# A change to a kernel

A Trainium2 kernel in raw Bass. Each change is traced through the code before it is run; then its result is given, and at the end why.

## The inputs

From the reference program:

~~~python
kernel_name = 'mk_adj_preln_d2_adj_r2_84d26c'
_drawn_inputs = setup_inputs
def setup_inputs(seed: int=0):
    np.random.seed(seed)
    _w = jnp.asarray
    def _rec_inputs():
        import jax
        import jax.numpy as jnp
        _gk = jax.random.key(seed)
        x = -0.0005207 + 1.001 * jax.random.normal(jax.random.fold_in(_gk, 1), (4096, 128), jnp.float32)
        _a = jax.random.bernoulli(jax.random.fold_in(_gk, 2), 0.00195312, (4096, 4096))
        _a = jnp.logical_or(_a, jnp.swapaxes(_a, -1, -2))
        _a = jnp.logical_or(_a, jnp.eye(4096, dtype=bool))
        adj = _a.astype(jnp.int32)
        return (x, adj)
    x, adj = _rec_inputs()
    def _L0_gnn_setup():
        import math
        import jax, jax.numpy as jnp
        import numpy as np
        N = 4096
        F_IN = 128
        F_OUT = 128
        key = jax.random.key(seed)
        ks = jax.random.split(key, 9)
        s = 1.0 / math.sqrt(F_IN)
        return {'x': jax.random.normal(ks[0], (N, F_IN), dtype=jnp.float32), 'adj': jax.random.randint(ks[1], (N, N), 0, 2, dtype=jnp.int32), 'Wq': jax.random.uniform(ks[2], (F_OUT, F_IN), jnp.float32, -s, s), 'bq': jax.random.uniform(ks[3], (F_OUT,), jnp.float32, -s, s), 'Wk': jax.random.uniform(ks[4], (F_OUT, F_IN), jnp.float32, -s, s), 'bk': jax.random.uniform(ks[5], (F_OUT,), jnp.float32, -s, s), 'Wv': jax.random.uniform(ks[6], (F_OUT, F_IN), jnp.float32, -s, s), 'bv': jax.random.uniform(ks[7], (F_OUT,), jnp.float32, -s, s)}
    _L0_gnn_all = _L0_gnn_setup()
    _L0_gnn_in = {k: v for k, v in _L0_gnn_all.items() if k in ('Wq', 'bq', 'Wk', 'bk', 'Wv', 'bv')}
    del _L0_gnn_all
    def _L1_gnn_setup():
        import jax, jax.numpy as jnp
        import numpy as np
        NEG_INF = -9000000000000000.0
        key = jax.random.key(seed)
        k1, k2, k3, k4 = jax.random.split(key, 4)
        N, F = (4096, 128)
        node = jax.random.normal(k1, (N, F), dtype=jnp.float32)
        adj = jax.random.randint(k2, (N, N), 0, 2, dtype=jnp.int32)
        W = jax.random.normal(k3, (F, F), dtype=jnp.float32) * (1.0 / np.sqrt(F))
        a = jax.random.normal(k4, (2 * F, 1), dtype=jnp.float32) * (1.0 / np.sqrt(F))
        return {'node': node, 'adj': adj, 'W': W, 'a': a}
    _L1_gnn_all = _L1_gnn_setup()
    _L1_gnn_in = {k: v for k, v in _L1_gnn_all.items() if k in ('W', 'a')}
    del _L1_gnn_all
    return {'x': x, 'adj': adj, 'L0_gnn_Wq': _L0_gnn_in['Wq'], 'L0_gnn_bq': _L0_gnn_in['bq'], 'L0_gnn_Wk': _L0_gnn_in['Wk'], 'L0_gnn_bk': _L0_gnn_in['bk'], 'L0_gnn_Wv': _L0_gnn_in['Wv'], 'L0_gnn_bv': _L0_gnn_in['bv'], 'L1_gnn_W': _L1_gnn_in['W'], 'L1_gnn_a': _L1_gnn_in['a']}
def setup_inputs(seed=0):
    import zlib
    import numpy as np
    out = dict(_drawn_inputs(seed))
    spreads = {}
    factors = {'L0_gnn_Wq': 5.81, 'L0_gnn_bq': 8.0, 'L0_gnn_Wk': 5.347, 'L0_gnn_bk': 8.0}
    for name, (base, spread) in spreads.items():
        noise = np.random.default_rng([zlib.crc32(name.encode()), seed]).standard_normal(out[name].shape)
        drawn = base * np.exp(spread * noise) if base else spread * noise
        out[name] = jnp.asarray(drawn.astype(out[name].dtype))
    for name, factor in factors.items():
        out[name] = (out[name] * factor).astype(out[name].dtype)
    return out
~~~

## The kernel

This version passes the check below. Parts that the changes do not touch are left out, as marked.

~~~python
from contextlib import ExitStack
import concourse.bass as bass
from concourse import mybir
DT = mybir.dt
F32, F32R, BF16, FP8, I32, U32, U16, U8 = DT.float32, DT.float32r, DT.bfloat16, DT.float8e4, DT.int32, DT.uint32, DT.uint16, DT.uint8
ALU = mybir.AluOpType
ACT = mybir.ActivationFunctionType
AX = mybir.AxisListType
N = 4096
D = 128
T = N // D
NC = T // 4
PART = 1024
# ... lines 14 to 21 left out
class Steps:
    def __init__(self, eng, sem, base=0):
        self.eng, self.sem, self.base, self.n = eng, sem, base, 0
    def mark(self, ins):
        self.n += 1
        ins.then_inc(self.sem, 1)
    def wait(self):
        self.eng.wait_ge(self.sem, self.base + self.n)
    def do(self, ins):
        self.mark(ins)
        self.wait()
def wait(eng, sem, value):
    if not isinstance(value, int) or value > 0:
        eng.wait_ge(sem, value)
# ... lines 36 to 39 left out
def norm_and_project(nc, tag, ident, eps, x_sb, stats, xc, hT, hooks, jobs, job_sems, x_in=None):
    def sem(name):
        return ctx.enter_context(nc.semaphore(f"{tag}_{name}"))
# ... lines 43 to 45 left out
    with ExitStack() as ctx:
        var_ready, root_ready, inverse_ready, h_ready = (
            sem(n) for n in ("var_ready", "root_ready", "inverse_ready", "h_ready"))
        transposed, hT_ready = sem("transposed"), sem("hT_ready")
        product, (high_out, product_read) = sem("product"), job_sems
        own = sem("vector_steps")
# ... lines 52 to 64 left out
        def _(act):
            hook("scalar", act)
            def roots(c):
                act.wait_ge(var_ready, c + 1)
                cs = slice(4 * c, 4 * c + 4) if x_in else slice(0, T)
# ... lines 70 to 74 left out
            def normalise(c):
                act.wait_ge(inverse_ready, c + 1)
                for t in range(4 * c, 4 * c + 4):
                    last = nc.scalar.activation(xc[:, t, :], x_sb[:, t, :], ACT.Identity, bias=shift[:, t:t + 1],
                                                scale=rstd[:, t:t + 1])
                last.then_inc(h_ready, 1)
            roots(0)
            hook("scalar_early")
            if x_in:
                normalise(0)
                roots(1)
                normalise(1)
                roots(2)
            hT_out(0)
            for c in range(NC):
                if x_in and c + 2 < NC:
                    normalise(c + 2)
# ... lines 92 to 102 left out
        def _(dve):
            steps = Steps(dve, own)
            hook("vector", dve, steps)
            def moments_of(c):
                dve.wait_ge(x_in[c], 16)
                for t in range(4 * c, 4 * c + 4):
                    last = nc.vector.bn_stats(bn[:, t, :], x_sb[:, t, :])
                steps.do(last)
                for t in range(4 * c, 4 * c + 4):
                    last = nc.vector.bn_aggr(moments[:, t, :], bn[:, t, :])
                last.then_inc(var_ready, 1)
            def all_moments():
# ... lines 115 to 117 left out
                nc.vector.tensor_tensor(mean, mean_e, mean_o, ALU.add)
                steps.do(nc.vector.tensor_tensor(var, m2_e, m2_o, ALU.add))
                nc.vector.scalar_tensor_tensor(out=root[:], in0=rstd[:], scalar=0.25, in1=rstd[:], op0=ALU.mult, op1=ALU.mult)
                steps.do(nc.vector.tensor_scalar(mean, mean, 0.5, None, ALU.mult))
                nc.vector.scalar_tensor_tensor(out=var, in0=var, scalar=1.0 / D, in1=root[:],
                                               op0=ALU.mult, op1=ALU.add).then_inc(var_ready, 1)
            def inverse(c):
                dve.wait_ge(root_ready, c + 1)
                cs = slice(4 * c, 4 * c + 4) if x_in else slice(0, T)
                steps.do(nc.vector.reciprocal(rstd[:, cs], root[:, cs]))
                if x_in:
                    nc.vector.scalar_tensor_tensor(out=shift[:, cs], in0=moments[:, cs, 0], scalar=-1.0, in1=rstd[:, cs],
                                                   op0=ALU.mult, op1=ALU.mult).then_inc(inverse_ready, 1)
            def normalise(c):
                for t in range(4 * c, 4 * c + 4):
                    last = nc.vector.tensor_scalar(xc[:, t, :], x_sb[:, t, :], moments[:, t, 0:1], rstd[:, t:t + 1],
                                                   ALU.subtract, ALU.mult)
                last.then_inc(h_ready, 1)
            if x_in:
                for c in range(2):
                    moments_of(c)
                    inverse(c)
                moments_of(2)
                hook("vector_early", dve, steps)
                inverse(2)
            else:
                all_moments()
                inverse(0)
                normalise(0)
                normalise(1)
            for c in range(NC):
                if x_in and c + 3 < NC:
                    moments_of(c + 3)
                if not x_in and c + 2 < NC:
                    normalise(c + 2)
# ... lines 153 to 184 left out
def build(nc, x, adj, wq, bq, wk, bk, wv, bv, w1, a1, out):
# ... lines 186 to 189 left out
    with ExitStack() as whole:
        def sb(ctx, name, shape, dt):
            return ctx.enter_context(nc.sbuf_tensor(name, shape, dt))
        def pb(ctx, name, shape, dt=F32):
            return ctx.enter_context(nc.psum_tensor(name, shape, dt))
        def sem(name):
            return whole.enter_context(nc.semaphore(name))
        ident = sb(whole, "ident", [D, D], F32)
        ones = sb(whole, "ones", [D, D], F32)
        eps = sb(whole, "eps", [D, 1], F32)
        w_next = sb(whole, "w_next", [D, D], F32)
        wa = sb(whole, "wa", [D, 2], F32)
        wa_rep = sb(whole, "wa_rep", [D, D], F32)
        bv_rep = sb(whole, "bv_rep", [D, D], F32)
        x_sb = sb(whole, "x_sb", [D, T, D], F32)
        stats = dict(bn=sb(whole, "bn", [D, T, 6], F32), moments=sb(whole, "moments", [D, T, 2], F32),
                     root=sb(whole, "root", [D, T], F32), rstd=sb(whole, "rstd", [D, T], F32), shift=sb(whole, "shift", [D, T], F32))
# ... lines 207 to 216 stand in the diff
        adj_in = [sem("adj_in_even"), sem("adj_in_odd")]
        words_in = [sem("words_in_even"), sem("words_in_odd")]
        def use_table(n, function):
            nc.scalar.activation(table_gate[:, n:n + 1], eps[:], function)
        with ExitStack() as first:
            k_hi = sb(first, "k_hi", [D, N], F32R)
            k_lo = sb(first, "k_lo", [D, N], F32R)
            q_hi = sb(first, "q_hi", [D, N], F32)
            q_lo = sb(first, "q_lo", [D, N], F32)
            v_parts = sb(first, "v_parts", [D, T, 2, D], BF16)
            adj_sb = [sb(first, f"adj_sb{i}", [D, N], I32) for i in range(2)]
            with ExitStack() as c1:
                xc = sb(c1, "xc", [D, T, D], F32)
# ... lines 230 to 235 left out
                pw = pb(c1, "pw", [D, 512])
# ... lines 237 to 261 left out
                def copy_turned(dve, steps):
                    dve.wait_ge(vectors_in, 16 * len(vectors))
                    nc.vector.tensor_scalar(bias[:, 2:3], bias[:, 0:1], float(D) ** -0.5, None, ALU.mult)
                    dve.wait_ge(turn_done, 1)
                    nc.vector.tensor_scalar(turned[0][:], pw[:, 0:D], float(D) ** -0.5, None, ALU.mult).then_inc(turn_read, 1)
# ... lines 267 to 280 left out
                def copy_extras(dve, steps):
                    dve.wait_ge(extras_done, 1)
                    steps.do(nc.vector.tensor_copy(wa[:], pw[:, 0:2]))
                    nc.vector.tensor_copy(bv_rep[:], pw[:, D:2 * D])
                    nc.vector.tensor_scalar(wa_rep[:], ident[:], 0.0, wa[:, 0:1], ALU.mult, ALU.add)
# ... lines 286 to 293 left out
                def q_low(ps, c):
                    return nc.vector.scalar_tensor_tensor(out=q_lo[:, cols(c)], in0=ps[:], scalar=bias[:, 2:3],
                                                          in1=q_hi[:, cols(c)], op0=ALU.add, op1=ALU.subtract)
# ... lines 297 to 300 left out
                def k_low(ps, c):
                    return nc.vector.scalar_tensor_tensor(out=k_lo[:, cols(c)], in0=ps[:], scalar=bias[:, 1:2],
                                                          in1=k_hi[:, cols(c)].bitcast(F32), op0=ALU.add, op1=ALU.subtract)
# ... lines 304 to 308 left out
                def v_high(ps, c):
                    return nc.scalar.activation(v_parts[:, 4 * c:4 * c + 4, 0, :], by_tile(ps), ACT.Copy)
                def v_low(ps, c):
                    return nc.vector.tensor_tensor(v_parts[:, 4 * c:4 * c + 4, 1, :], by_tile(ps),
                                                   v_parts[:, 4 * c:4 * c + 4, 0, :], ALU.subtract)
                norm_and_project(nc, "first", ident, eps, x_sb, stats, xc, hT,
                                 dict(sync=load_x, gpsimd=constants, scalar=load_weights, vector_early=copy_turned,
                                      tensor=constants_in, tensor_early=turn_weights, tensor_end=extras,
                                      vector_end=copy_extras),
                                 [(q_product, q_high, q_low), (k_product, k_high, k_low), (v_product, v_high, v_low)],
                                 (sem("first_high_out"), sem("first_product_read")), x_in)
            mask_ready = sem("mask_ready")
            q_ready, s_ready, masked = sem("q_strip_ready"), sem("scores_ready"), sem("scores_masked")
            max_ready, exp_done, low_ready = sem("max_ready"), sem("exp_done"), sem("pT_low_ready")
# ... lines 323 to 333 stand in the diff
                pT_high = [sb(c2, f"pT_high{i}", [D, 512], BF16) for i in range(4)]
                pT_low = [sb(c2, f"pT_low{i}", [D, 512], BF16) for i in range(4)]
                q_strip = [sb(c2, f"q_strip{i}", [D, 2, D], F32R) for i in range(2)]
                acc_sb = sb(c2, "acc_sb", [D, 2, D], F32)
                att = sb(c2, "att", [D, D], F32)
                att_pos = sb(c2, "att_pos", [D, D], F32)
                att_neg = sb(c2, "att_neg", [D, D], F32)
                att_exp = sb(c2, "att_exp", [D, D], F32)
                ps_s = [pb(c2, f"ps_s{i}", [D, PART]) for i in range(2)]
                ps_t = [pb(c2, f"ps_t{i}", [D, 512]) for i in range(3)]
                ps_a = pb(c2, "ps_acc", [D, 2, D])
                mask_bytes = [sb(c2, f"mask_bytes{i}", [D, N], U8) for i in range(2)]
                block = c2.enter_context(nc.Block())
                def all_periods(eng, period):
                    for b in range(4):
                        period(0, b, 2)
                    with eng.Fori(1, NC - 1) as c:
                        for b in range(4):
# ... lines 352 to 355 left out
                def _(sp):
                    def load(c, b):
                        wait(sp, bytes_ready, 4 * c + b - 1)
# ... lines 359 to 372 left out
                    for b in range(2):
                        sp.wait_ge(m_stored[b], 16 * T // 2)
                @block.gpsimd
                def _(pool):
                    nc.gpsimd.memset(pool_gate[:, 0:1], 0.0).then_inc(gate_ready, 1)
                    pool.wait_ge(gate_ready, 1)
                    def make_bytes(c, b):
                        s = 4 * c + b
                        pool.wait_ge(adj_in[b % 2], 32 * c + 16 * (b // 2 + 1))
                        if not (isinstance(c, int) and s < 2):
                            pool.wait_ge(m_stored[b % 2], 16 * (s // 2) if isinstance(s, int) else 32 * c + 16 * (b // 2))
                        if not isinstance(s, int):
                            nc.gpsimd.tensor_tensor(pool_gate[:, 1 + b:2 + b], pool_gate[:, 0:1], pool_gate[:, 0:1], ALU.add)
                        nc.gpsimd.tensor_scalar(mask_bytes[b % 2][:], adj_sb[b % 2][:], 1.0, 0.0, ALU.min, ALU.max).then_inc(bytes_ready, 1)
                    def make_mask(c, b):
                        s = 4 * c + b
                        pool.wait_ge(bytes_ready, s + 1)
                        if not (isinstance(c, int) and s < 2):
                            pool.wait_ge(masked, 4 * (s - 2) + 4)
                        if not isinstance(s, int):
                            nc.gpsimd.tensor_tensor(pool_gate[:, 1 + b:2 + b], pool_gate[:, 0:1], pool_gate[:, 0:1], ALU.add)
# ... lines 394 to 399 stand in the diff
                        steps.do(nc.gpsimd.tensor_tensor(att_exp[:], att_exp[:], ones[:], ALU.subtract))
                        steps.do(nc.gpsimd.tensor_tensor(att_exp[:], att_exp[:], att_pos[:], ALU.add))
                        xs = x_sb[:, s, :] if isinstance(s, int) else x_sb[:, bass.ds(s, 1), :].rearrange("p o f -> p (o f)")
                        nc.gpsimd.tensor_tensor(xs, xs, att_exp[:], ALU.add).then_inc(epi_done, 1)
# ... lines 404 to 406 left out
                            make_mask(0, b)
                    def period(c, b, ahead):
                        last = isinstance(c, int) and c == NC - 1
                        if not (isinstance(c, int) and 4 * c + b < 2):
# ... lines 411 to 420 stand in the diff
                    def copy_q(t, par):
                        src = bass.ds(t * D, D) if not isinstance(t, int) else slice(t * D, t * D + D)
                        nc.scalar.activation(q_strip[par][:, 0, :], q_hi[:, src], ACT.Copy).then_inc(q_ready, 1)
                        nc.scalar.activation(q_strip[par][:, 1, :], q_lo[:, src], ACT.Copy).then_inc(q_ready, 1)
# ... lines 425 to 427 left out
                        sc = scores[bn % 2][:, PART * k:PART * k + PART]
                        nc.scalar.activation(sc, sc, ACT.Exp, bias=neg_max[:, bn:bn + 1],
                                             accum_out=row_sum[:, bn, k:k + 1]).then_inc(exp_done, 1)
                    def copy_pT(s, j):
# ... lines 432 to 441 stand in the diff
                        nc.scalar.activation(att_neg[:], att[:], ACT.Relu, scale=-1.0).then_inc(att_cut, 1)
                        nc.scalar.activation(att_pos[:], att[:], ACT.Relu)
                        act.wait_ge(att_cut, s + 1)
                        nc.scalar.activation(att_exp[:], att_neg[:], ACT.Exp, scale=-1.0).then_inc(att_exp_ready, 1)
                    copy_q(0, 0)
                    copy_q(1, 1)
                    for k in range(NP):
                        exps(0, 0, k)
                    def period(c, b, ahead):
# ... lines 451 to 462 stand in the diff
                            exps(s + 1, bn, 0)
                            exps(s + 1, bn, 1)
                        copy_pT(s, 4)
                        copy_pT(s, 5)
                        if ahead:
                            exps(s + 1, bn, 2)
                        copy_pT(s, 6)
                        if ahead:
                            exps(s + 1, bn, 3)
                        copy_pT(s, 7)
# ... lines 473 to 479 stand in the diff
                def _(dve):
                    def add_mask(n, bn, ks):
                        if ks[0] == 0:
                            dve.wait_ge(mask_ready, n + 1)
                        for k in ks:
                            wait(dve, t_done, 8 * (n - 2) + 2 * k + 2)
                            dve.wait_ge(s_ready, 4 * n + k + 1)
                            nc.vector.memset(gate[:, NP * bn + k:NP * bn + k + 1], 0.0)
                            part = slice(PART * k, PART * k + PART)
                            nc.vector.tensor_tensor_reduce(
                                out=scores[bn % 2][:, part], in0=ps_s[k % 2][:], in1=mask[bn % 2][:, part], scale=1.0,
                                scalar=LOWEST, op0=ALU.add, op1=ALU.max, accum_out=row_max[:, bn, k:k + 1]).then_inc(masked, 1)
                    def find_max(n, bn):
                        dve.wait_ge(masked, 4 * n + 4)
                        nc.vector.tensor_reduce(out=neg_max[:, bn:bn + 1], in_=row_max[:, bn, :], axis=AX.X,
                                                op=ALU.max, negate=True).then_inc(max_ready, 1)
                    def low_part(s, j):
# ... lines 497 to 512 stand in the diff
                        if not isinstance(s, int):
                            xs, bn = (m.rearrange("p o f -> p (o f)") for m in (xs, bn))
                        nc.vector.bn_stats(bn, xs)
                    add_mask(0, 0, (0, 1, 2, 3))
                    find_max(0, 0)
                    add_mask(1, 1, (0, 1))
# ... lines 519 to 524 stand in the diff
                        low_part(s, 1)
                        if ahead:
                            add_mask(s + 1, bn, (3,))
# ... lines 528 to 535 stand in the diff
                        low_part(s, 5)
                        low_part(s, 6)
# ... lines 538 to 550 stand in the diff
                        if k == 0:
                            pe.wait_ge(q_ready, 2 * n + 2)
                        wait(pe, masked, 4 * n + k - 1)
                        q = q_strip[bn % 2]
                        for h in range(2):
# ... lines 556 to 561 left out
                    def transpose(s, b, j):
                        if j % 2 == 0:
                            pe.wait_ge(exp_done, 4 * s + j // 2 + 1)
                        wait(pe, low_ready, 8 * s + (j - 2 if j >= 3 else (-1, 0, -2)[j]))
                        for i in range(4):
                            col = 512 * j + D * i
                            last = nc.tensor.transpose(ps_t[j % 3][:, D * i:D * i + D], scores[b % 2][:, col:col + D], ident[:])
                        last.then_inc(t_done, 1)
                    def times_v(s, j):
                        pe.wait_ge(low_ready, 8 * s + j + 1)
                        if j == 0:
                            wait(pe, acc_out, s)
                        for i in range(4):
                            part = slice(D * i, D * i + D)
                            t = 4 * j + i
                            nc.tensor.matmul(ps_a[:], pT_high[j % 4][:, part], v_parts[:, t, :, :], start=(t == 0), stop=False)
                            last = nc.tensor.matmul(ps_a[:, 0, :], pT_low[j % 4][:, part], v_parts[:, t, 0, :], start=False,
                                                    stop=(t == T - 1))
                        last.then_inc(pv_done, 1)
                    for k in range(NP):
                        make_scores(0, 0, k)
                    make_scores(1, 1, 0)
# ... lines 584 to 593 stand in the diff
                        times_v(s, 0)
                        transpose(s, b, 3)
                        times_v(s, 1)
                        if ahead == 2:
                            make_scores(s + 2, (b + 2) % 4, 0)
                        transpose(s, b, 4)
                        times_v(s, 2)
                        transpose(s, b, 5)
                        times_v(s, 3)
                        transpose(s, b, 6)
                        times_v(s, 4)
# ... lines 605 to 613 stand in the diff
            neg_s2 = sb(second, "neg_s2", [D, T], F32)
            s1_row = sb(second, "s1_row", [D, N], F32)
            v1 = [sb(second, f"v1_{i}", [D, T, D + 1], F32) for i in range(2)]
            h_sum = sb(second, "h_sum", [D, D], F32)
            top = sb(second, "top", [D, 2], F32)
# ... lines 619 to 628 left out
            def compare_bytes(par, src, t):
                return nc.vector.tensor_scalar(by_key_tile(lower[par], t, U8), src.rearrange("p (s i) -> p s i", s=4),
                                               neg_s2[:, t:t + 1], 128.0, ALU.is_lt, ALU.mult)
# ... lines 632 to 644 left out
            signs_ready, scaled_ready, lower_ready, parts_ready = (
                sem("signs_ready"), sem("mask_scaled"), sem("lower_part_ready"), sem("mask_cut"))
            with ExitStack() as c3:
# ... lines 648 to 651 left out
                pw2 = pb(c3, "pw2", [D, 512])
                high_out, product_read = sem("second_high_out"), sem("second_product_read")
                top_ready, top_t, top_d, top_b = sem("top_ready"), sem("top_turned"), sem("top_diag_ready"), sem("top_spread")
# ... lines 655 to 667 left out
                def s_weights(ps, c):
                    s2 = ps[:, 1:8:2]
                    nc.scalar.activation(v1[0][:, 4 * c:4 * c + 4, D], s2, ACT.Exp)
                    nc.scalar.activation(v1[1][:, 4 * c:4 * c + 4, D], s2, ACT.Exp, scale=LEAK)
                    return nc.scalar.activation(s_col[:, 4 * c:4 * c + 4, :], ps[:, 0:8].rearrange("p (t k) -> p t k", k=2), ACT.Copy)
                def weigh(ps, c):
                    nc.vector.tensor_scalar(neg_s2[:, 4 * c:4 * c + 4], s_col[:, 4 * c:4 * c + 4, 1], -1.0, None, ALU.mult)
                    for i in range(2):
                        w = v1[i][:, 4 * c:4 * c + 4, D]
                        last = nc.vector.scalar_tensor_tensor(out=v1[i][:, 4 * c:4 * c + 4, 0:D], in0=chunk(h_sb, c), scalar=0.0,
                                                              in1=w.unsqueeze(2).to_broadcast([D, 4, D]),
                                                              op0=ALU.max, op1=ALU.mult)
# ... lines 680 to 682 left out
                def s1_copy(ps, c):
                    return nc.scalar.activation(s1_row[:, 512 * c:512 * c + 512], ps[:], ACT.Copy)
# ... lines 685 to 705 left out
                def hw_add(ps, c):
                    return nc.vector.tensor_tensor(chunk(x_sb, c), chunk(x_sb, c), ps[:].rearrange("p (t f) -> p t f", f=D), ALU.add)
                def find_top(dve, steps):
# ... lines 709 to 711 left out
                    steps.mark(nc.vector.tensor_reduce(out=hT_total[:], in_=hT_sum[:], axis=AX.X, op=ALU.add))
                    nc.vector.tensor_reduce(out=top[:, 0:1], in_=s_col[:, :, 1], axis=AX.X, op=ALU.max)
                    steps.do(nc.vector.tensor_reduce(out=top[:, 1:2], in_=s_col[:], axis=AX.XY, op=ALU.max,
                                                     apply_absolute_value=True))
                    nc.vector.tensor_scalar(hT_diag[:], ident[:], hT_total[:], None, ALU.mult).then_inc(top_ready, 1)
# ... lines 717 to 723 left out
                    steps.do(nc.vector.tensor_reduce(out=top_turned[:], in_=pw2[0:2, 0:D], axis=AX.X, op=ALU.max))
                    nc.vector.tensor_scalar(top_diag[:], ident[0:2, 0:2], top_turned[:], None, ALU.mult).then_inc(top_d, 1)
# ... lines 726 to 728 left out
                    steps.do(nc.vector.tensor_copy(top[:], pw2[:, 0:2]))
                    steps.do(nc.vector.tensor_scalar(flag[:], top[:, 1:2], SAFE, None, ALU.is_le))
# ... lines 731 to 741 left out
            prep_exp, ac_ready = sem("prep_exponents"), sem("ac_ready")
            row_copied, strip_done = sem("row_copied"), sem("strip_summed")
            sums_out, epi2, stored = sem("sums_out"), sem("result_ready"), [sem("even_results_stored"), sem("odd_results_stored")]
            own2 = sem("second_vector_steps")
            g_adj, g_mask, g_max, g_exp, g_split = (sem(f"g_{n}") for n in ("adj_in", "mask_ready", "max", "exp", "split"))
            g_t, g_pT, g_pv, g_acc, g_out, g_stored = (
                sem(f"g_{n}") for n in ("transposed", "pT_ready", "pv_done", "acc_out", "out_ready", "stored"))
            g_own, g_high, g_diag, g_spread = sem("g_vector_steps"), sem("g_h_high"), sem("g_s2_diag"), sem("g_s2_spread")
            g_s2 = sem("g_s2_row_ready")
            with ExitStack() as c4:
                ac = sb(c4, "ac", [D, 2, T], F32)
                scalar_gate = sb(c4, "scalar_gate", [D, 2], F32)
                z_top = sb(c4, "z_top", [D, T], F32)
# ... lines 755 to 757 left out
                both = sb(c4, "both", [D, D + 1], F32)
# ... lines 759 to 763 left out
                ps_x = [[pb(c4, f"ps_x{i}{k}", [D, D + 1, 2]) for k in range(2)] for i in range(2)]
                ps_t = [pb(c4, f"g_ps_t{i}", [D, 512]) for i in range(2)]
                ps_a = pb(c4, "g_ps_acc", [D, 2, D])
# ... lines 767 to 776 left out
                def tile_of(m, s):
                    return m[:, s, :] if isinstance(s, int) else m[:, bass.ds(s, 1), :].rearrange("p o f -> p (o f)")
# ... lines 779 to 791 left out
                def _(sp):
                    def fast(sp):
# ... lines 794 to 808 left out
                        for b in range(2):
                            sp.wait_ge(stored[b], 16 * T // 2)
                    def general(sp):
                        def strip(c, b):
                            s = 4 * c + b
                            wait(sp, g_mask, s)
# ... lines 815 to 822 left out
                        sp.wait_ge(g_stored, 16 * T)
                    choose(sp, fast, general)
                @block.vector
                def _(dve):
                    def fast(dve):
                        steps = Steps(dve, own2)
                        s1 = s_col[:, :, 0]
                        steps.do(nc.vector.tensor_scalar(z_top[:], s1, top[:, 0:1], None, ALU.add))
                        steps.do(nc.vector.scalar_tensor_tensor(out=z_top[:], in0=z_top[:], scalar=LEAK, in1=z_top[:],
                                                                op0=ALU.mult, op1=ALU.max))
                        nc.vector.tensor_tensor(ac[:, 0, :], s1, z_top[:], ALU.subtract)
                        nc.vector.scalar_tensor_tensor(out=ac[:, 1, :], in0=s1, scalar=LEAK, in1=z_top[:],
                                                       op0=ALU.mult, op1=ALU.subtract).then_inc(prep_exp, 1)
                        first_steps = steps.n
                        def cut(g, par, b):
                            s = 4 * g + b
                            if b == 0:
                                dve.wait_ge(words_in[par], 64 * (g // 2 + 1) if isinstance(g, int) else 32 * g + (64 if par == 0 else 32))
# ... lines 841 to 849 left out
                        def result(g, par, b):
# ... lines 851 to 854 left out
                            steps.do(nc.vector.tensor_tensor(total[:], x4[:, 0], x4[:, 1], ALU.add))
                            steps.do(nc.vector.tensor_tensor(both[:], total[:, :, 0], total[:, :, 1], ALU.add))
                            steps.do(nc.vector.tensor_scalar(empty[:], both[:, D:D + 1], 0.0, None, ALU.is_equal))
                            steps.mark(nc.vector.scalar_tensor_tensor(out=numer[:], in0=h_sum[:], scalar=empty[:], in1=both[:, 0:D],
                                                                      op0=ALU.mult, op1=ALU.add))
                            steps.do(nc.vector.scalar_tensor_tensor(out=denom[:], in0=empty[:], scalar=float(N), in1=both[:, D:D + 1],
                                                                    op0=ALU.mult, op1=ALU.add))
                            steps.do(nc.vector.reciprocal(recip[:], denom[:]))
                            assert steps.n == F_STEPS
                            wait(dve, stored[b % 2], 32 * g + 16 * (b // 2))
                            nc.vector.scalar_tensor_tensor(out=res[b % 2][:], in0=numer[:], scalar=recip[:], in1=tile_of(x_sb, s),
                                                           op0=ALU.mult, op1=ALU.add).then_inc(epi2, 1)
# ... lines 867 to 886 left out
                    def general(dve):
# ... lines 888 to 890 left out
                        for c in range(NC + 1):
                            if c < NC:
                                wait(dve, g_spread, c - 1)
                                for b in range(4):
                                    last = nc.vector.tensor_scalar(pT_g[c % 2][:, D * b:D * b + D], ident[:],
                                                                   s_col[:, 4 * c + b, 1:2], None, ALU.mult)
# ... lines 897 to 902 left out
                        def strip(s):
# ... lines 904 to 906 left out
                            nc.vector.tensor_scalar(mask_g.rearrange("p (g k w) -> p g k w", w=D, k=2), src,
                                                    0.0, NEG, ALU.is_le, ALU.mult).then_inc(g_mask, 1)
                            wait(dve, g_t, 8 * s)
                            s1 = s_col[:, s, 0:1] if isinstance(s, int) else s_col[:, bass.ds(s, 1), 0]
                            steps.do(nc.vector.tensor_scalar(scores, s2_row[:], s1, None, ALU.add))
                            steps.do(nc.vector.scalar_tensor_tensor(out=scores, in0=scores, scalar=LEAK, in1=scores,
                                                                    op0=ALU.mult, op1=ALU.max))
                            dve.wait_ge(g_mask, s + 1)
                            nc.vector.memset(gate[:, 0:1], 0.0)
                            for k in range(NP):
                                part = slice(PART * k, PART * k + PART)
                                ins = nc.vector.tensor_tensor_reduce(
                                    out=scores[:, part], in0=scores[:, part], in1=mask_g[:, part], scale=1.0, scalar=LOWEST,
                                    op0=ALU.add, op1=ALU.max, accum_out=row_max[:, 0, k:k + 1])
                            steps.do(ins)
# ... lines 922 to 925 left out
                            steps.do(nc.vector.reciprocal(inv_sum[:, 1:2], row_sum[:, 0, 0:1]))
                            dve.wait_ge(g_acc, s + 1)
                            wait(dve, g_stored, 16 * s)
                            steps.do(nc.vector.tensor_tensor(numer[:], acc_g[:, 0], acc_g[:, 1], ALU.add))
                            nc.vector.scalar_tensor_tensor(out=res[0][:], in0=numer[:], scalar=inv_sum[:, 1:2], in1=tile_of(x_sb, s),
                                                           op0=ALU.mult, op1=ALU.add).then_inc(g_out, 1)
                            assert steps.n == G_STEPS
                        strip(0)
                        with dve.Fori(1, T) as s:
# ... lines 935 to 937 left out
                def _(act):
                    def fast(act):
# ... lines 940 to 942 left out
                        def copy_sums(g, par, b):
                            s = 4 * g + b
                            act.wait_ge(strip_done, s + 1)
                            wait(act, epi2, s - 7)
                            for k in range(2):
                                w = ac[:, k, s:s + 1] if isinstance(s, int) else ac[:, k, bass.ds(s, 1)]
                                last = nc.scalar.activation(sums[4 * par + b][:, k], ps_x[b % 2][k][:], ACT.Copy, scale=w)
                            last.then_inc(sums_out, 1)
                        def body(g, par, more=True):
                            if more:
                                act.wait_ge(signs_ready, g + 1)
                                src = (slice(512 * (g + 1), 512 * (g + 2)) if isinstance(g, int) else bass.ds(g * 512 + 512, 512))
                                nc.scalar.activation(s1_block[:], s1_row[:, src], ACT.Copy).then_inc(row_copied, 1)
                                act.wait_ge(row_copied, g + 1)
                                wait(act, strip_done, 4 * g)
# ... lines 958 to 972 left out
                    def general(act):
                        nc.scalar.activation(h_parts[:, :, 0, :], h_sb[:], ACT.Relu).then_inc(g_high, 1)
                        def strip(s):
# ... lines 976 to 978 left out
                            for j in range(NC):
                                act.wait_ge(g_t, 8 * s + j + 1)
                                wait(act, g_pv, 8 * s + j - 1)
                                nc.scalar.activation(pT_g[j % 2], ps_t[j % 2][:], ACT.Copy).then_inc(g_pT, 1)
                            act.wait_ge(g_pv, 8 * s + 8)
                            wait(act, g_out, s)
                            nc.scalar.activation(acc_g, ps_a[:], ACT.Copy).then_inc(g_acc, 1)
# ... lines 986 to 990 left out
                def _(pe):
                    def fast(pe):
                        def body(g, par):
                            for b in range(4):
                                s = 4 * g + b
                                pe.wait_ge(parts_ready, s + 1)
                                wait(pe, sums_out, s - 1)
# ... lines 998 to 1006 left out
                    def general(pe):
# ... lines 1008 to 1011 left out
                        def strip(s):
                            pe.wait_ge(g_split, s + 1)
                            wait(pe, g_acc, s)
                            for j in range(NC + 1):
                                if j < NC:
                                    wait(pe, g_pT, 8 * s + j - 1)
# ... lines 1018 to 1048 left out
~~~

## The check

Each version is built for the chip and then run in the instruction-level simulator with its race detector on. The run must end, and the outputs must be finite and agree with the reference within bounds. A version can fail by a data race, a semaphore race, a deadlock, NaN or inf, wrong values, a read of memory that it has not written, or a refusal by the build. The simulator fills memory that was never written with NaN and refuses most reads of bytes that still belong to an earlier tile.

## Change 1, to the kernel above

~~~diff
--- before.py
+++ after.py
@@ -207,10 +207,11 @@
         row_max = sb(whole, "row_max", [D, 4, NP], F32)
         neg_max = sb(whole, "neg_max", [D, 4], F32)
         row_sum = sb(whole, "row_sum", [D, 4, NP], F32)
-        pool_gate = sb(whole, "pool_gate", [D, 5], F32)
+        pool_gate = sb(whole, "pool_gate", [D, 9], F32)
         table_gate = sb(whole, "table_gate", [D, 3], F32)
         gate = sb(whole, "gate", [D, 4 * NP + 1], F32)
         inv_sum = sb(whole, "inv_sum", [D, 2], F32)
+        inv_by_parity = sb(whole, "inv_by_parity", [D, 2], F32)
         const_ready, loaded, x_in = sem("const_ready"), sem("weights_loaded"), [sem(f"x_in{c}") for c in range(NC)]
         turn_done, turn_read = sem("weight_turned"), sem("turned_copied")
         extras_done, vectors_in = sem("extras_done"), sem("vectors_loaded")
@@ -323,11 +324,11 @@
             t_done, pT_ready, pv_done = sem("p_transposed"), sem("pT_ready"), sem("pv_done")
             acc_out, att_ready, att_exp_ready, epi_done = (
                 sem("acc_out"), sem("att_ready"), sem("att_exp_ready"), sem("epilogue_done"))
-            att_cut = sem("att_cut")
-            own, pool_own = sem("vector_steps"), sem("pool_steps")
+            att_cut, halves_added = sem("att_cut"), sem("acc_halves_added")
+            own, pool_own, inv_ready = sem("vector_steps"), sem("pool_steps"), sem("inv_sum_ready")
             gate_ready = sem("pool_gate_ready")
             bytes_ready, m_stored = sem("mask_bytes_ready"), [sem("even_masks_stored"), sem("odd_masks_stored")]
-            STEPS = 3
+            STEPS = 1
             with ExitStack() as c2:
                 mask = [sb(c2, f"mask_neg{i}", [D, N], BF16) for i in range(2)]
                 scores = [sb(c2, f"scores{i}", [D, N], F32) for i in range(2)]
@@ -394,6 +395,14 @@
                         out = mask[b % 2][:].rearrange("p (g k w) -> p g k w", w=D, k=2)
                         src = mask_bytes[b % 2][:].rearrange("p (g w k) -> p g k w", w=D, k=2)
                         nc.gpsimd.tensor_scalar(out, src, -NEG, NEG, ALU.mult, ALU.add).then_inc(mask_ready, 1)
+                    def add_halves(s, b):
+                        pool.wait_ge(acc_out, s + 1)
+                        if not isinstance(s, int):
+                            nc.gpsimd.tensor_tensor(pool_gate[:, 5 + b:6 + b], pool_gate[:, 0:1], pool_gate[:, 0:1], ALU.add)
+                        wait(pool, att_exp_ready, s)
+                        nc.gpsimd.tensor_tensor(acc_sb[:, 0, :], acc_sb[:, 0, :], acc_sb[:, 1, :], ALU.add).then_inc(halves_added, 1)
+                        pool.wait_ge(halves_added, s + 1)
+                        nc.gpsimd.tensor_tensor(att[:], acc_sb[:, 0, :], bv_rep[:], ALU.add).then_inc(att_ready, 1)
                     def add_elu(s):
                         steps = Steps(pool, pool_own, 2 * s)
                         pool.wait_ge(att_exp_ready, s + 1)
@@ -411,10 +420,13 @@
                             add_elu(4 * c + b - 2)
                         if not (last and b > 1):
                             make_mask(c + (b + 2) // 4, (b + 2) % 4)
+                        if not (isinstance(c, int) and 4 * c + b < 1):
+                            add_halves(4 * c + b - 1, (b - 1) % 4)
                         if not (last and b > 0):
                             make_bytes(c + (b + 3) // 4, (b + 3) % 4)
                     all_periods(pool, period)
                     add_elu(T - 2)
+                    add_halves(T - 1, 3)
                     add_elu(T - 1)
                 @block.scalar
                 def _(act):
@@ -432,10 +444,11 @@
                         act.wait_ge(t_done, 8 * s + j + 1)
                         wait(act, pv_done, 8 * s + j - 3)
                         nc.scalar.activation(pT_high[j % 4][:], ps_t[j % 3][:], ACT.Copy).then_inc(pT_ready, 1)
-                    def acc_copy(s):
+                    def acc_copy(s, b):
                         act.wait_ge(pv_done, 8 * s + 8)
                         wait(act, att_ready, s)
-                        nc.scalar.activation(acc_sb[:], ps_a[:], ACT.Copy).then_inc(acc_out, 1)
+                        act.wait_ge(inv_ready, s + 1)
+                        nc.scalar.activation(acc_sb[:], ps_a[:], ACT.Copy, scale=inv_by_parity[:, b % 2:b % 2 + 1]).then_inc(acc_out, 1)
                     def elu_exp(s):
                         act.wait_ge(att_ready, s + 1)
                         wait(act, epi_done, s)
@@ -451,12 +464,12 @@
                         s, bn = 4 * c + b, (b + 1) % 4
                         first = isinstance(c, int) and c == 0 and b == 0
                         copy_pT(s, 0)
-                        if not first:
-                            acc_copy(s - 1)
                         if ahead == 2:
                             act.wait_ge(s_ready, 4 * s + 4)
                             copy_q(s + 2, b % 2)
                         copy_pT(s, 1)
+                        if not first:
+                            acc_copy(s - 1, b + 1)
                         copy_pT(s, 2)
                         copy_pT(s, 3)
                         if ahead:
@@ -473,7 +486,7 @@
                         if not first:
                             elu_exp(s - 1)
                     all_periods(act, period)
-                    acc_copy(T - 1)
+                    acc_copy(T - 1, 3)
                     elu_exp(T - 1)
                     use_table(1, ACT.Sqrt)
                 @block.vector
@@ -497,16 +510,11 @@
                         dve.wait_ge(pT_ready, 8 * s + j + 1)
                         nc.vector.tensor_tensor(pT_low[j % 4][:], ps_t[j % 3][:], pT_high[j % 4][:],
                                                 ALU.subtract).then_inc(low_ready, 1)
-                    def normalise(s, b):
+                    def inverse_sum(s, b):
                         steps = Steps(dve, own, STEPS * s)
                         steps.do(nc.vector.tensor_reduce(out=inv_sum[:, 0:1], in_=row_sum[:, b, :], axis=AX.X, op=ALU.add))
-                        steps.do(nc.vector.reciprocal(inv_sum[:, 1:2], inv_sum[:, 0:1]))
-                        dve.wait_ge(acc_out, s + 1)
-                        wait(dve, att_exp_ready, s)
-                        wait(dve, epi_done, s)
-                        steps.do(nc.vector.tensor_tensor(acc_sb[:, 0, :], acc_sb[:, 0, :], acc_sb[:, 1, :], ALU.add))
-                        nc.vector.scalar_tensor_tensor(out=att[:], in0=acc_sb[:, 0, :], scalar=inv_sum[:, 1:2], in1=bv_rep[:],
-                                                       op0=ALU.mult, op1=ALU.add).then_inc(att_ready, 1)
+                        wait(dve, acc_out, s - 1)
+                        nc.vector.reciprocal(inv_by_parity[:, b % 2:b % 2 + 1], inv_sum[:, 0:1]).then_inc(inv_ready, 1)
                     def moments_of(s):
                         last = s if isinstance(s, int) else bass.ds(s, 1)
                         xs, bn = x_sb[:, last], stats["bn"][:, last]
@@ -519,6 +527,8 @@
                     def period(c, b, ahead):
                         s, bn = 4 * c + b, (b + 1) % 4
                         first = isinstance(c, int) and c == 0 and b == 0
+                        if not first:
+                            inverse_sum(s - 1, (b + 3) % 4)
                         low_part(s, 0)
                         if ahead:
                             add_mask(s + 1, bn, (2,))
@@ -528,8 +538,6 @@
                             find_max(s + 1, bn)
                         low_part(s, 2)
                         low_part(s, 3)
-                        if not first:
-                            normalise(s - 1, (b + 3) % 4)
                         if ahead == 2:
                             add_mask(s + 2, (b + 2) % 4, (0,))
                         low_part(s, 4)
@@ -538,13 +546,14 @@
                         if ahead == 2:
                             add_mask(s + 2, (b + 2) % 4, (1,))
                         low_part(s, 7)
-                        if not first and not (isinstance(c, int) and s < 2):
-                            moments_of(s - 2)
+                        if not (isinstance(c, int) and s < 3):
+                            dve.wait_ge(epi_done, s - 2)
+                            moments_of(s - 3)
                     all_periods(dve, period)
-                    normalise(T - 1, 3)
-                    moments_of(T - 2)
-                    dve.wait_ge(epi_done, T)
-                    moments_of(T - 1)
+                    inverse_sum(T - 1, 3)
+                    for s in range(T - 3, T):
+                        dve.wait_ge(epi_done, s + 1)
+                        moments_of(s)
                 @block.tensor
                 def _(pe):
                     def make_scores(n, bn, k):
@@ -584,10 +593,15 @@
                     make_scores(1, 1, 1)
                     def period(c, b, ahead):
                         s, bn = 4 * c + b, (b + 1) % 4
+                        first = isinstance(c, int) and c == 0 and b == 0
                         transpose(s, b, 0)
+                        if not first:
+                            times_v(s - 1, 6)
                         if ahead:
                             make_scores(s + 1, bn, 2)
                         transpose(s, b, 1)
+                        if not first:
+                            times_v(s - 1, 7)
                         if ahead:
                             make_scores(s + 1, bn, 3)
                         transpose(s, b, 2)
@@ -605,9 +619,10 @@
                         if ahead == 2:
                             make_scores(s + 2, (b + 2) % 4, 1)
                         transpose(s, b, 7)
-                        for j in range(5, NC):
-                            times_v(s, j)
+                        times_v(s, 5)
                     all_periods(pe, period)
+                    times_v(T - 1, 6)
+                    times_v(T - 1, 7)
         with ExitStack() as second:
             h_sb = sb(second, "h_sb", [D, T, D], F32)
             s_col = sb(second, "s_col", [D, T, 2], F32)
~~~

### Trace

1. The diff, hunk by hunk.
- Storage: `pool_gate` goes from 5 to 9 columns. `inv_by_parity` [D,2] F32 is new.
- Semaphores: `halves_added` and `inv_ready` are new. `STEPS` goes from 3 to 1.
- Pool: `add_halves(s, b)` adds the halves of `acc_sb`, then `bv_rep`, into `att`. It is called in each period after `make_mask`, and again in the tail.
- Scalar: `acc_copy` waits on `inv_ready`, scales by `inv_by_parity`, and moves behind `copy_pT(s, 1)`.
- Vector: `normalise` becomes `inverse_sum` and moves to the period's head. `moments_of` lags three strips behind an explicit `epi_done` wait.
- Tensor: `times_v(s-1, 6)` and `times_v(s-1, 7)` move into the next period, with a tail after the last.

2. Parity of the reciprocal. For s = 4c+b, Vector calls `inverse_sum(s - 1, (b + 3) % 4)` and Scalar calls `acc_copy(s - 1, b + 1)`. At b=0 these give slots 3%2=1 and 1%2=1. At b=3 they give 2%2=0 and 4%2=0. The tail uses 3 in both. The `row_sum` slot (b+3)%4 is that of strip s-1. The scale therefore belongs to the right strip.

3. Is `row_sum` complete when the reduce now runs at the head of period s? Vector has already passed `low_part(s-1, 7)`, which waits `pT_ready >= 8s`. That copy waited `t_done >= 8s`, and the transpose with j=6 waited `exp_done >= 4(s-1)+4`. All four sums of strip s-1 are written. In the tail, `inverse_sum(31)` follows `low_part(31, 7)` in the same way.

4. Vector hazards inside `inverse_sum`. A same-engine read after write needs a semaphore, as the Trainium skill's VectorE page warns. `steps.do` on the reduce supplies it: base s, one step, wait `own >= s+1`. The reciprocal has no self-wait, but Vector does not read its result. Could the next reduce overwrite `inv_sum[:, 0:1]` during the old reciprocal? `acc_copy(s-1)` waits `inv_ready >= s`, Scalar then issues `copy_pT(s, 2)`, and Vector waits for that in `low_part(s, 2)`. The old read is over long before period s+1.

5. Reuse of `inv_by_parity`. The reciprocal for strip s overwrites the slot that `acc_copy(s-2)` read. `wait(dve, acc_out, s - 1)` requires copies 0..s-2 done. For s=2 the value is 1, covering strip 0. For s=31 it is 30, covering strip 29. The first two writes skip the wait or have no previous reader. Each slot is written before its read through `inv_ready >= s+1`.

6. The scaled copy. An ACTIVATE takes a [128,1] pointer scale, and PSUM input is legal on Scalar. The fast path's printed `copy_sums` uses the same form. Scaling both halves first gives (a0+a1)·r up to rounding, then `bv_rep` is added, so the mathematical result is unchanged. GpSimd operands `acc_sb`, `att` and `bv_rep` are all SBUF tensors, so its ban on PSUM is respected.

7. Waits removed with `normalise`: `acc_out >= s+1`, `att_exp_ready >= s`, `epi_done >= s`.
- The first two reappear on Pool, guarding the read of `acc_sb` and the overwrite of `att`.
- `att` is read by the two Relus of `elu_exp(s-1)`. Both precede the Exp on Scalar's strict FIFO, and that Exp increments `att_exp_ready`.
- The third had also protected `moments_of`. It is replaced by `dve.wait_ge(epi_done, s - 2)` before `moments_of(s - 3)`, which means `add_elu(s-3)` has finished.
- Trips: s=3 reads tile 0 after count 1; s=31 reads tile 28 after 29; the tail reads 29, 30, 31 after 30, 31, 32. All 32 tiles are covered once.

8. Pool's own dependencies. Consecutive Pool instructions are not a barrier between cores, but `pool.wait_ge(halves_added, s + 1)` separates the two adds. `acc_copy(s+1)` waits `att_ready >= s+1`, after both reads of `acc_sb`. Gate column 5+b, with b in 0..3, reaches at most 8, so nine columns hold it. Its read column 0 is written and waited before the loop. The gate rewrite of one column comes four periods later, with many Pool waits between.

9. Delayed products and slot reuse.
- `copy_pT(s, 0)` through `copy_pT(s, 3)` wait `pv_done >= 8s-3 .. 8s`. These counts correspond to products 4, 5, 6, 7 of strip s-1, since `times_v(s-1, j)` yields 8(s-1)+j+1. The order of products is unchanged, so the counts still name the right buffer.
- `pT_low` is written only after the matching `pT_ready`.
- `transpose(s, 0)` needs `low_ready >= 8s-1` for `ps_t[0]`; `transpose(s, 1)` needs 8s for `ps_t[1]`. Neither depends on the moved products.

10. Accumulator bank. Does `times_v(s, 0)` with `start` wipe strip s-1 too early? Both late products are issued before `transpose(s, b, 2)`, and `times_v(s, 0)` waits `acc_out >= s`. `acc_copy(s-1)` waits `pv_done >= 8s`, so PE and Scalar do not meet in `ps_a`. Shapes give ps_s four banks, ps_t three and ps_a one; the transposes go to other banks and do not clear its bits.

11. Deadlock, period 1. PE runs transpose(1,0), times_v(0,6) at `low_ready` 7, make_scores(2,2) at `masked` 9, transpose(1,1) at 8, times_v(0,7), make_scores(2,3) at `masked` 10, transpose(1,2). Parts 0 and 1 of strip 2 were masked in Vector's period 0. Scalar's copy_pT(1,1) needs `t_done` 10, which is available. `acc_copy(0)` needs `pv_done` 8 and `inv_ready` 1, and Vector gives the latter before any wait on period 1. copy_pT(1,2) then proceeds.

12. Middle period s=10. `acc_copy(9)` needs `att_ready >= 9`, from `add_halves(8)` in Pool's period 9. That needs `acc_out >= 9` and `att_exp_ready >= 8`, from Scalar's periods 9 and 8. Pool's preceding `make_mask(11)` needs `masked >= 40`, finished in Vector's period 8 or 9. Pool's period 10 starts with `add_elu(8)`, fed by Scalar's end of period 9; then `make_mask(12)` needs `masked` 44, from Vector's period 9 and the early part of period 10 at most, and does not follow `add_halves(9)`. Checking exactly: 4·10+4=44 is strip 10, whose last part is masked in Vector's period 9. Vector's `add_mask(12, 0)` can therefore get its mask. Its late `epi_done >= 8` comes from Pool's period 9. Every edge goes backwards in period or position.

13. Last period and tail. Scalar ends period 31 with `elu_exp(30)`, fed by `add_halves(30)`. PE finishes products 6 and 7; Vector supplies `inv_ready` 32; `acc_copy(31)` follows; Pool has done `add_elu(30)` after `att_exp_ready` 31, then `add_halves(31)`; `elu_exp(31)` waits `epi_done` 31; `add_elu(31)` gives 32; Vector's last moments follow. No cycle.

14. The new semaphores each have one incrementing engine and monotone waits. The body of `exps` before its activation and the fixed register use of the builder are left out; they cannot decide the verdict. The added columns hold 24 bytes per partition.

15. No fault is found. The riskiest new access is Scalar's read of `inv_by_parity` while Vector reuses two slots; `act.wait_ge(inv_ready, s + 1)` and `wait(dve, acc_out, s - 1)` close it. The forecast is a pass, with residual doubt in unprinted builder limits on waits and registers.

Verdict before the run: it passes the check (chance of passing: 87 in 100).

### Result

The version passed the check. It also gave the right result on a Trainium2 chip.

## Why change 1 passed

A near version failed with a data race:

~~~text
PsumBankConflict: PSUM bank conflict (core 0): DVE READ(ps_acc) and the earlier PE WRITE(ps_acc) both use PSUM bank 7, partitions 0-31, and nothing orders them: the earlier instruction is PE instruction #310 and engine DVE is only synchronized with PE instructions through #278.
Prior Instruction I-2537 :  PE Matmult out=[dt.float32@ps_acc_set+256:[[512, 128], [1, 128]]] in=[dt.bfloat16@v_parts_set+3072:[[8192, 128], [1, 128]], dt.bfloat16@pT_low3_set:[[512, 128], [1, 128]]] start_tensor_calc=False stop_tensor_calc=False tile_size=(128, 128) tile_position=(0, 0) 
[cut]
~~~

From that version to this one (the hunks that bear on the fault; 7 others are left out):

~~~diff
--- before.py
+++ after.py
@@ -322,10 +323,11 @@
             max_ready, exp_done, low_ready = sem("max_ready"), sem("exp_done"), sem("pT_low_ready")
             t_done, pT_ready, pv_done = sem("p_transposed"), sem("pT_ready"), sem("pv_done")
-            att_ready, att_exp_ready, epi_done = sem("att_ready"), sem("att_exp_ready"), sem("epilogue_done")
-            att_cut = sem("att_cut")
-            own, pool_own = sem("vector_steps"), sem("pool_steps")
+            acc_out, att_ready, att_exp_ready, epi_done = (
+                sem("acc_out"), sem("att_ready"), sem("att_exp_ready"), sem("epilogue_done"))
+            att_cut, halves_added = sem("att_cut"), sem("acc_halves_added")
+            own, pool_own, inv_ready = sem("vector_steps"), sem("pool_steps"), sem("inv_sum_ready")
             gate_ready = sem("pool_gate_ready")
             bytes_ready, m_stored = sem("mask_bytes_ready"), [sem("even_masks_stored"), sem("odd_masks_stored")]
-            STEPS = 3
+            STEPS = 1
             with ExitStack() as c2:
                 mask = [sb(c2, f"mask_neg{i}", [D, N], BF16) for i in range(2)]
@@ -341,5 +343,5 @@
                 ps_s = [pb(c2, f"ps_s{i}", [D, PART]) for i in range(2)]
                 ps_t = [pb(c2, f"ps_t{i}", [D, 512]) for i in range(3)]
-                ps_a = pb(c2, "ps_acc", [D, 2, 2, D])
+                ps_a = pb(c2, "ps_acc", [D, 2, D])
                 mask_bytes = [sb(c2, f"mask_bytes{i}", [D, N], U8) for i in range(2)]
                 block = c2.enter_context(nc.Block())
@@ -432,4 +445,9 @@
                         wait(act, pv_done, 8 * s + j - 3)
                         nc.scalar.activation(pT_high[j % 4][:], ps_t[j % 3][:], ACT.Copy).then_inc(pT_ready, 1)
+                    def acc_copy(s, b):
+                        act.wait_ge(pv_done, 8 * s + 8)
+                        wait(act, att_ready, s)
+                        act.wait_ge(inv_ready, s + 1)
+                        nc.scalar.activation(acc_sb[:], ps_a[:], ACT.Copy, scale=inv_by_parity[:, b % 2:b % 2 + 1]).then_inc(acc_out, 1)
                     def elu_exp(s):
                         act.wait_ge(att_ready, s + 1)
@@ -451,4 +469,6 @@
                             copy_q(s + 2, b % 2)
                         copy_pT(s, 1)
+                        if not first:
+                            acc_copy(s - 1, b + 1)
                         copy_pT(s, 2)
                         copy_pT(s, 3)
@@ -467,4 +487,5 @@
                             elu_exp(s - 1)
                     all_periods(act, period)
+                    acc_copy(T - 1, 3)
                     elu_exp(T - 1)
                     use_table(1, ACT.Sqrt)
@@ -490,15 +511,9 @@
                         nc.vector.tensor_tensor(pT_low[j % 4][:], ps_t[j % 3][:], pT_high[j % 4][:],
                                                 ALU.subtract).then_inc(low_ready, 1)
-                    def normalise(s, b):
+                    def inverse_sum(s, b):
                         steps = Steps(dve, own, STEPS * s)
                         steps.do(nc.vector.tensor_reduce(out=inv_sum[:, 0:1], in_=row_sum[:, b, :], axis=AX.X, op=ALU.add))
-                        steps.do(nc.vector.reciprocal(inv_sum[:, 1:2], inv_sum[:, 0:1]))
-                        dve.wait_ge(pv_done, 8 * s + 8)
-                        wait(dve, att_exp_ready, s)
-                        wait(dve, epi_done, s)
-                        steps.do(nc.vector.scalar_tensor_tensor(out=acc_sb[:], in0=ps_a[:, b % 2, 1, :], scalar=inv_sum[:, 1:2],
-                                                                in1=bv_rep[:], op0=ALU.mult, op1=ALU.add))
-                        nc.vector.scalar_tensor_tensor(out=att[:], in0=ps_a[:, b % 2, 0, :], scalar=inv_sum[:, 1:2], in1=acc_sb[:],
-                                                       op0=ALU.mult, op1=ALU.add).then_inc(att_ready, 1)
+                        wait(dve, acc_out, s - 1)
+                        nc.vector.reciprocal(inv_by_parity[:, b % 2:b % 2 + 1], inv_sum[:, 0:1]).then_inc(inv_ready, 1)
                     def moments_of(s):
                         last = s if isinstance(s, int) else bass.ds(s, 1)
@@ -522,6 +539,4 @@
                         low_part(s, 2)
                         low_part(s, 3)
-                        if not first:
-                            normalise(s - 1, (b + 3) % 4)
                         if ahead == 2:
                             add_mask(s + 2, (b + 2) % 4, (0,))
@@ -561,13 +577,13 @@
                             last = nc.tensor.transpose(ps_t[j % 3][:, D * i:D * i + D], scores[b % 2][:, col:col + D], ident[:])
                         last.then_inc(t_done, 1)
-                    def times_v(s, b, j):
+                    def times_v(s, j):
                         pe.wait_ge(low_ready, 8 * s + j + 1)
                         if j == 0:
-                            wait(pe, att_ready, s - 1)
+                            wait(pe, acc_out, s)
                         for i in range(4):
                             part = slice(D * i, D * i + D)
                             t = 4 * j + i
-                            nc.tensor.matmul(ps_a[:, b % 2], pT_high[j % 4][:, part], v_parts[:, t, :, :], start=(t == 0), stop=False)
-                            last = nc.tensor.matmul(ps_a[:, b % 2, 0, :], pT_low[j % 4][:, part], v_parts[:, t, 0, :], start=False,
+                            nc.tensor.matmul(ps_a[:], pT_high[j % 4][:, part], v_parts[:, t, :, :], start=(t == 0), stop=False)
+                            last = nc.tensor.matmul(ps_a[:, 0, :], pT_low[j % 4][:, part], v_parts[:, t, 0, :], start=False,
                                                     stop=(t == T - 1))
                         last.then_inc(pv_done, 1)
~~~

The place most easily broken is the accumulator's bank. In the near version `ps_a` is `[D, 2, 2, D]`: 2,048 bytes, so both parity halves share one 2 KiB bank. Of PE's products, `normalise(s - 1)` waited only for its own strip's (`dve.wait_ge(pv_done, 8 * s + 8)` in its own s), and the next strip's first product, besides its `low_ready` wait, needed only `wait(pe, att_ready, s - 1)`. PE could therefore fill one half while Vector read the other.

The message fits. Offset 256 is parity 1, and `pT_low3` with `v_parts` offset 3072 is t = 12, the first tile of j = 3. `low_part(s, 3)`, which releases that product, stands just before `normalise(s - 1)`. The Vector read is likely one of its two `scalar_tensor_tensor`s, since the message does not name the instruction.

Here `ps_a` holds one strip. `act.wait_ge(pv_done, 8 * s + 8)` holds `acc_copy` until all eight products are done, and `wait(pe, acc_out, s)` before j = 0 holds the next strip until the copy has finished. Vector no longer reads the bank. The message, which names a bank and partitions and no columns for the read, fits a check to which disjoint columns do not matter; the Trainium skill's PSUM page gives the same rule, per bank and quadrant, and says the chip raises an error. The near version on a chip: not run.

The trace in hindsight. The forecast was right. Step 10 decided it: `pv_done >= 8s` one way, `acc_out >= s` the other, on the one `ps_a` bank. Step 15 ranked `inv_by_parity` as riskiest, but the near version broke at the accumulator.

Step 1 is false in "called in each period": `add_halves` is skipped in the first, where 4c+b = 0. Step 12's "period 8 or 9" for `masked >= 40` is period 8, where part 3 of strip 9 is masked. Its "early part of period 10 at most" for 44 is too loose as well: it is period 9, as the same step then says.

Step 14 set aside the left-out part of `exps` and unseen register use; the pass settles that doubt for the build and simulator, and the chip run gave the right result.

To carry over. When a PSUM accumulator is split by parity or its reader moves to another engine, add up the bytes per bank and check both orders, last product before read and read before the next strip's first product; disjoint columns of one bank do not separate two engines.
